# A change to a kernel

A Trainium2 kernel in raw Bass for eight cores. Each change is traced through the code before it is run; then its result is given, and at the end why.

## The inputs

From the reference program:

~~~python
kernel_name = 'mk_flamingo_gated_d1_seqx_r8_2c33f2'
~~~

The reference program's inputs, by name, type and shape, before any split over the cores:

~~~text
x: float32 [128, 64, 128]
ctx_1024: float32 [128, 64, 128]
mask_BxS2_ff1: float32 [128, 64]
g_xattn: float32 [1]
g_ffn: float32 [1]
L0_xattn_wq: float32 [128, 128]
L0_xattn_bq: float32 [128]
L0_xattn_wk: float32 [128, 128]
L0_xattn_bk: float32 [128]
L0_xattn_wv: float32 [128, 128]
L0_xattn_bv: float32 [128]
L0_ffn_gate_w: float32 [16, 128]
L0_ffn_expert_bias: float32 [16]
L0_ffn_w1: float32 [16, 128, 128]
L0_ffn_w2: float32 [16, 128, 128]
L0_ffn_w3: float32 [16, 128, 128]
L0_ffn_sw1: float32 [128, 128]
L0_ffn_sw2: float32 [128, 128]
L0_ffn_sw3: float32 [128, 128]
~~~

## The kernel

This version passes the check below. Parts that the changes do not touch are left out, as marked.

~~~python
from contextlib import ExitStack
import numpy as np
import concourse.bass as bass
from concourse import mybir
F32 = mybir.dt.float32
F32R = mybir.dt.float32r
F16 = mybir.dt.float16
U32 = mybir.dt.uint32
ALU = mybir.AluOpType
ACT = mybir.ActivationFunctionType
AX_X = mybir.AxisListType.X
CORES = 8
BATCH_ALL, SEQ, DIM = 128, 64, 128
HEADS, DH = 16, 8
EXPERTS, TOP_K = 16, 4
BATCH = BATCH_ALL // CORES
TOKENS = BATCH * SEQ
TILES = TOKENS // 128
QT = 256
QB, QTILES = QT // SEQ, QT // 128
QUARTERS = TOKENS // QT
PROJ = ((0, 1), (1, 2), (2, 4))
CHUNKS = ((0, 2), (2, 4))
GROUPS, GH = 4, 4
PAIRS = HEADS // 2
TERMS = 3
SROWS = TERMS * 32 + 2
KROWS = SROWS + 2
VCOLS = 2 * DH + 1
STEPS = EXPERTS + 1
RING = 4
GATE_GROUPS = ((0, 1), (1, 3), (3, 7), (7, 11), (11, EXPERTS))
WARM = 7
SHIFT = 16.0
SHIFT_PAIR = float(np.full(2, SHIFT, np.float16).view(np.float32)[0])
SCALE = float(1.0 / np.sqrt(DH))
EPS = 1e-5
NEVER = 1e30
PIECES = ((0, 3), (3, 8), (8, 13), (13, STEPS))
PACK_A = {"wk3": GROUPS * 96, "bk3": GROUPS, "ident": 128}
PACK_B = {"wq3": GROUPS * 96, "wv": DIM, "bq3": GROUPS, "head": GH, "tanh_in": 2, "bv": DIM, "ebias": EXPERTS,
          "ids": EXPERTS, "gateT": EXPERTS, "wq": DIM, "wk": DIM, "bq": 1, "bk": 1}
def attend(q, fill):
    def ahead(step, quarter, *batches):
        if quarter >= QUARTERS:
            return []
        return [(step, quarter * QB + b) for b in batches] if batches else [(step, quarter)]
    n = 2 * QTILES * q
    early = q > 0
    third = ahead("scores", q + 1, 2) + ahead("max", q + 1, 2)
    fourth = ahead("scores", q + 1, 3) + ahead("max", q + 1, 3)
    slots = [[("st", n), ("st", n + 1)],
             [("st", n + 2)] + ahead("scores", q + 1, 0, 1) if q == 1 else third + [("st", n + 2)],
             ([("st", n + 3)] + third + fourth if q == 1 else fourth + [("st", n + 3)]) + ahead("neg", q + 1) + [("pv", n)],
             ahead("maxT", q + 1) + (ahead("diag", q + 2) if early else []),
             [("pv", n + 1), ("norm", 2 * q)],
             [("pv", n + 2)] + (ahead("scores", q + 2, 0) if early else []),
             [("pv", n + 3)] + (ahead("scores", q + 2, 1) if early else ahead("diag", q + 2)) +
             ([("norm", 2 * q + 1)] if q + 1 < QUARTERS else []),
             ahead("max", q + 2, 0, 1)]
    if q == 0:
        slots[2:4] = [fourth + [("st", n + 3)] + ahead("neg", q + 1), ahead("maxT", q + 1) + [("pv", n)]]
    if q == CHUNKS[0][1]:
        slots[1:4] = [third + fourth + ahead("neg", q + 1), [("st", n + 2)] + ahead("maxT", q + 1) + [("st", n + 3)], [("pv", n)]]
        slots[5:] = []
    return [step for i, slot in enumerate(slots) for step in slot + fill.get(i, [])]
def schedule():
    s = [("ln1_stats", 0), ("ln1_scale", 0), ("k_fast", 0), ("xT", 0), ("ln1_stats", 1), ("q_fast", 0), ("diag", 0)]
    s += [("q_slow", 1), ("k_slow", 1), ("q_rest", 1), ("k_rest", 1), ("q_stack", 1), ("k_stack", 1), ("scores", 0)]
    s += [("scores", 1), ("w_high", 0), ("w_rest", 0), ("max", 0), ("max", 1), ("scores", 2), ("scores", 3)]
    s += [("w_high", 1), ("w_rest", 1), ("w_high", 2), ("w_rest", 2), ("k_slow", 2), ("max", 2), ("max", 3)]
    s += [("neg", 0), ("maxT", 0), ("ln1_scale", 1), ("k_rest", 2), ("small", 0), ("v", 0), ("v_sum", 0), ("xT", 1)]
    s += [("q_slow", 2), ("v_split", 0), ("diag", 1), ("q_rest", 2)]
    s += attend(0, {0: [("scores", 4), ("scores", 5), ("max", 4), ("max", 5)],
                    3: [("q_stack", 2), ("k_stack", 2), ("v", 1), ("v_sum", 1)], 5: [("v_split", 1)], 6: [("w2_load", 0)]})
    s += attend(1, {2: [("v", 2)], 3: [("v_sum", 2), ("w2_high", 0), ("v_split", 2), ("ln2_stats", 0), ("w2_high", 1),
                                       ("w2_high", 2)]})
    s += attend(2, {1: [("ln2_stats", 1), ("w2_rest", 0), ("w2_rest", 1), ("w2_rest", 2)],
                    2: [("ln2_scale", 0), ("ln2_scale", 1)],
                    3: [("x2T", 0), ("x2T", 1), ("x2_rest", 0), ("x2_rest", 1)]})
    s += attend(3, {0: [("logits", 0)] + [("router", 0, part) for part in range(6)], 1: [("pv", 10), ("pv", 11)],
                    2: [("w_high", 3), ("gexp", 0), ("silu_table", 0), ("up", 0, 0), ("router", 0, 6), ("router", 0, 7)],
                    3: [("norm", 5), ("up", 0, 1), ("gateT", 0)], 5: [("up", 1, 0)]})
    table = {(0, 0): [("w_rest", 3)], (0, 1): [("w2_high", 3), ("norm", TILES - 1), ("ln2_stats", 2)],
             (0, 2): [("ln2_scale", 2), ("ln2_stats", 3)], (0, 3): [("ln2_scale", 3), ("w2_rest", 3)],
             (0, 4): [("x2T", 2)], (0, 5): [("x2_rest", 2), ("x2T", 3)], (0, 6): [("x2_rest", 3)],
             (0, 8): [("logits", 1), ("router", 1, 0), ("router", 1, 1)], (0, 9): [("router", 1, 2), ("router", 1, 3)],
             (0, 10): [("router", 1, 4)], (0, 11): [("router", 1, 5)],
             (0, 12): [("gexp", 1), ("router", 1, 6), ("router", 1, 7)], (0, 15): [("gateT", 1)],
             (1, 4): [("y", 0)], (1, 6): [("out", 0)]}
    for c in range(len(CHUNKS)):
        for step in range(STEPS):
            s += table.get((c, step), []) + [("ffn", c, step)]
    return s + [("downs", 1), ("y", 1), ("out", 1)]
def after(eng, sem, count):
    if count > 0:
        eng.wait_ge(sem, count)
def build(nc, x, ctxT, mask, pack_a, pack_b, w1T, w2T, w3T, out):
    with ExitStack() as ctx:
        def sb(name, shape, dt=F32):
            return ctx.enter_context(nc.sbuf_tensor(name, shape, dt))
        def sem(name):
            return ctx.enter_context(nc.semaphore(name))
        def sems(name, n):
            return [sem(f"{name}{i}") for i in range(n)]
        x_t = x.rearrange("b s d -> (b s) d").rearrange("(t p) d -> p t d", p=128)
        out_t = out.rearrange("b s d -> (b s) d").rearrange("(t p) d -> p t d", p=128)
        mask_scr = nc.dram_tensor("mask_scr", [2, TOKENS], F16, kind="Internal").ap()
        q_scr, k_scr = (nc.dram_tensor(n, [128, 2, TOKENS], F16, kind="Internal").ap() for n in ("q_scr", "k_scr"))
        gate_scr = nc.dram_tensor("gate_scr", [EXPERTS, TOKENS], F32, kind="Internal").ap()
        pack_a_s, pack_b_s = sb("pack_a_s", list(pack_a.shape)), sb("pack_b_s", list(pack_b.shape))
        const = {}
        for pack, widths in ((pack_a_s, PACK_A), (pack_b_s, PACK_B)):
            at = 0
            for name, width in widths.items():
                const[name] = pack[:, at:at + width]
                at += width
        wk3, bk3, ident = (const[n] for n in PACK_A)
        wq3, wv, bq3, head, tanh_in, bv, ebias, ids, gateT, wq, wk, bq, bk = (const[n] for n in PACK_B)
        id16 = sb("id16", [128, 128], F16)
        tanh_s, bv_s = sb("tanh_s", [128, 2]), sb("bv_s", [128, DIM])
        mask_s = sb("mask_s", [BATCH, SEQ])
        mask_h, mask_l = sb("mask_h", [BATCH, SEQ], F16), sb("mask_l", [BATCH, SEQ], F16)
        gate_hl = sb("gate_hl", [128, 2 * EXPERTS], F32R)
        warm = sb("warm", [128, 2])
        bearer = sb("bearer", [128, 1])
        w1_h, w1_l, w3_h, w3_l = (sb(n, [128, STEPS, 128], F32R) for n in ("w1_h", "w1_l", "w3_h", "w3_l"))
        w2_h, w2_l = (sb(n, [128, STEPS, 128], F32R) for n in ("w2_h", "w2_l"))
        x_s, xn, x1 = (sb(n, [128, TILES, DIM]) for n in ("x_s", "xn", "x1"))
        att, x2, out_s = x1, xn, x_s
        st, mv = sb("st", [128, 2, TILES, 6]), sb("mv", [128, 2, TILES, 2])
        ve, rs, mhalf = sb("ve", [128, 2, TILES]), sb("rs", [128, 2, TILES]), sb("mhalf", [128, TILES])
        neg_mean, shift = sb("neg_mean", [128, TILES]), sb("shift", [128, TILES])
        ctx_s, xnT = sb("ctx_s", [128, TOKENS]), sb("xnT", [128, TOKENS])
        LATE = TOKENS - QT * PROJ[0][1]
        q_hl, k_hl = (sb(n, [128, 2, LATE], F16) for n in ("q_hl", "k_hl"))
        q_h, q_l, k_h, k_l = q_hl[:, 0, :], q_hl[:, 1, :], k_hl[:, 0, :], k_hl[:, 1, :]
        q_stack, k_stack = (sb(n, [KROWS, GROUPS, TOKENS], F16) for n in ("q_stack", "k_stack"))
        q_diag = sb("q_diag", [KROWS, 2 * QB, GROUPS, GH, SEQ], F16)
        v_s = sb("v_s", [128, TILES, DIM])
        v_h, v_l = (sb(n, [128, TILES, PAIRS, 2 * VCOLS], F16) for n in ("v_h", "v_l"))
        row_max = sb("row_max", [128, BATCH, GROUPS, 2])
        neg_max = sb("neg_max", [128, QUARTERS, 2, QB * GROUPS * 2], F16)
        maxT_s = sb("maxT_s", [2 * QB * GROUPS * 2, QUARTERS, 128], F16)
        probs, probs_h, probs_l = (sb(n, [128, RING, 512], dt)
                                   for n, dt in (("probs", F32), ("probs_h", F16), ("probs_l", F16)))
        prob, prob_h, prob_l = ([m[:, i, :] for i in range(RING)] for m in (probs, probs_h, probs_l))
        inv_sum = sb("inv_sum", [128, TILES, PAIRS, 2])
        x2_h, x2_l = sb("x2_h", [128, TOKENS], F32R), sb("x2_l", [128, TOKENS], F32R)
        lg, biased, chosen, masked, shifted, gexp, gate = (
            sb(n, [128, TILES, EXPERTS]) for n in ("lg", "biased", "chosen", "masked", "shifted", "gexp", "gate"))
        top8, top8_at = sb("top8", [128, TILES, 8]), sb("top8_at", [128, TILES, 8], U32)
        top_at = sb("top_at", [128, TILES, 8])
        hit = sb("hit", [128, TOP_K, TILES, EXPERTS])
        top, gsum, ginv = (sb(n, [128, TILES]) for n in ("top", "gsum", "ginv"))
        gateTr = xnT[0:EXPERTS, :]
        CH = QT * max(b - a for a, b in CHUNKS)
        gated_hid = prob[2:4]
        silu, hid = ([m[:, 2 * i:2 * i + 2, :].rearrange("p r n -> p (r n)").bitcast(F32) for i in range(2)]
                          for m in (probs_l, probs_h))
        u_h, u_l = ([sb(f"{n}{i}", [128, CH], F32R) for i in range(3)] for n in ("u_h", "u_l"))
        gate_b = sb("gate_b", [128, EXPERTS, CH])
        STAGED = 3 * STEPS * 128
        staged = gate_b.rearrange("p e t -> p (e t)")[:, EXPERTS * CH - STAGED:]
        w1_in, w3_in, w2_in = (staged[:, i * STEPS * 128:(i + 1) * STEPS * 128].rearrange("p (e i) -> p e i", i=128)
                               for i in range(3))
        yT = v_s.rearrange("p t d -> p (t d)")[:, 0:CH]
        bank = [ctx.enter_context(nc.psum_tensor(f"bank{i}", [128, 512], F32)) for i in range(8)]
        H1, H3, Y, O, W, M = (0, 1), (2, 4), (3, 5), 4, (5, 6), 7
        K_BANKS = (0, 1, 2, 3)
        Q_BANKS = (4, 5, 6, 0)
        KEY_BANKS = (None, 7, 4)
        V_BANKS = (3, 2, 2)
        X2_BANKS = (2, 7, 5, 6)
        OUT_BANKS = (6, 7)
        def out_bank(t):
            return Y[0] if t % 2 else O
        d_pack_a, d_pack_b, d_mask, d_mask_scr, d_mask_k = (
            sem(n) for n in ("d_pack_a", "d_pack_b", "d_mask", "d_mask_scr", "d_mask_k"))
        d_x, d_ctx, d_out = sems("d_x", len(CHUNKS)), sems("d_ctx", len(PROJ)), sem("d_out")
        d_w1, d_w3, d_w2 = sems("d_w1_", len(PIECES)), sems("d_w3_", len(PIECES)), sem("d_w2")
        d_q_scr, d_q, d_k_scr, d_k = sem("d_q_scr"), sem("d_q"), sem("d_k_scr"), sem("d_k")
        d_max, d_scr = sems("d_max", QUARTERS), sem("d_scr")
        d_gate = sems("d_gate", len(GATE_GROUPS))
        c_tanh, c_mask, c_id16, c_gate, c_bv = (
            sem(f"c_{n}") for n in ("tanh", "mask", "id16", "gate", "bv"))
        z_stack, z_v, z_ones = sem("z_stack"), sem("z_v"), sem("z_ones")
        w_hi, w_lo, w2_hi, w2_lo = (sem(n) for n in ("w_hi", "w_lo", "w2_hi", "w2_lo"))
        ln_stats, ln_mv, ln_ve, ln_rs, ln_neg, ln_shift, ln1_xn, ln2_x2 = (
            sem(f"ln_{n}") for n in ("stats", "mv", "ve", "rs", "neg", "shift", "xn", "x2"))
        z_half, z_warm = sem("z_half"), sem("z_warm")
        xT_t, xT_c = sem("xT_t"), sem("xT_c")
        k3_mm, k3_hi, k3_lo, q3_mm, q3_hi, q3_lo = (
            sem(n) for n in ("k3_mm", "k3_hi", "k3_lo", "q3_mm", "q3_hi", "q3_lo"))
        q_mm, q_hi, q_lo, k_mm, k_hi, k_lo = (sem(n) for n in ("q_mm", "q_hi", "q_lo", "k_mm", "k_hi", "k_lo"))
        v_mm, v_sum, v_hi, v_lo = (sem(n) for n in ("v_mm", "v_sum", "v_hi", "v_lo"))
        q_diagd, s_mm, s_max, s_neg, s_negl, m_t, m_c = (
            sem(f"a_{n}") for n in ("q_diagd", "s_mm", "s_max", "s_neg", "s_negl", "m_t", "m_c"))
        st_mm, p_exp, p_lo, pv_mm, o_inv, o_norm, x1_add = (
            sem(f"a_{n}") for n in ("st_mm", "p_exp", "p_lo", "pv_mm", "o_inv", "o_norm", "x1_add"))
        x2_t, x2_hi, x2_lo, lg_mm, r_chain, r_exp, g_done, g_t, g_c = (
# ... lines 202 to 205 left out
        STACK = TERMS * 16
        LAST = STEPS * len(CHUNKS) - 1
        ROUTER, ROUTER_EXP = 13, 11
        def tiles(part):
            return range(part[0] * QTILES, part[1] * QTILES)
        def tile_slice(part):
            return slice(part[0] * QTILES, part[1] * QTILES)
        def cols(part):
            return slice(part[0] * QT, part[1] * QT)
        def width(part):
            return QT * (part[1] - part[0])
        def late(part):
            return slice(cols(part).start - width(PROJ[0]), cols(part).stop - width(PROJ[0]))
        def proj_of(q):
            return next(i for i, (a, b) in enumerate(PROJ) if a <= q < b)
        def chunk_of(q):
            return next(i for i, (a, b) in enumerate(CHUNKS) if a <= q < b)
        def expert(f):
            c, s = divmod(f, STEPS)
            return s - 1 if c == 0 else (s + 1) % STEPS - 1
        def gated_ready(eng, f):
            if expert(f) < 0:
                eng.wait_ge(f_hid, f + 1)
            else:
                eng.wait_ge(f_gated, gated(f + 1))
        def probs_done(eng, f):
            if f < 2:
                eng.wait_ge(pv_mm, 2 * TILES - RING + 2 * f + 2)
                eng.wait_ge(p_lo, 2 * TILES - 1 + f)
        def gated(f):
            return sum(expert(i) >= 0 for i in range(f))
        def v_view(m, t, b):
            return m[64 * b:64 * b + 64, t, :, b * VCOLS:b * VCOLS + 2 * DH]
        def v_rows(t, b):
            return v_s[64 * b:64 * b + 64, t, :].rearrange("p t (a d) -> p t a d", a=PAIRS)
        def half_tiles(c, half):
            a = CHUNKS[c][0] * QTILES + half * QTILES
            return slice(a, a + QTILES)
        def diag_slot(q):
            return slice(q % 2 * QB, q % 2 * QB + QB)
        def stack_batches(q):
            return q_stack[0:SROWS, :, q * QT:(q + 1) * QT].rearrange("r g (b n) -> r b g n", n=SEQ)
        def spread_maxima(eng, q):
            eng.wait_ge(m_c, q + 1)
            eng.dma_start(
                q_diag[SROWS:KROWS, diag_slot(q), :, :, :].rearrange("h b g (a j) s -> h (b g a) (j s)", j=2),
                maxT_s[:, q, :]).then_inc(d_max[q], 16)
        block = ctx.enter_context(nc.Block())
        @block.sync
        def _(sp):
            def load_x(i):
                sp.dma_start(x_s[:, tile_slice(CHUNKS[i]), :], x_t[:, tile_slice(CHUNKS[i]), :]).then_inc(d_x[i], 16)
            def load_ctx(i):
                sp.dma_start(ctx_s[:, cols(PROJ[i])], ctxT[:, cols(PROJ[i])]).then_inc(d_ctx[i], 16)
            def load_weights(n):
                a, b = PIECES[n]
                for w_in, w, landed in ((w1_in, w1T, d_w1[n]), (w3_in, w3T, d_w3[n])):
                    sp.dma_start(w_in[:, a:b, :], w.rearrange("p (e i) -> p e i", i=128)[:, a:b, :]).then_inc(landed, 16)
# ... lines 264 to 273 left out
            sp.wait_ge(d_mask_scr, 32)
            sp.wait_ge(z_stack, 2)
            sp.dma_start(k_stack[TERMS * 32:SROWS, :, :],
                         mask_scr.unsqueeze(1).to_broadcast([2, GROUPS, TOKENS])).then_inc(d_mask_k, 16)
            load_ctx(2)
            load_weights(2)
            load_weights(3)
            for step, n, *more in schedule():
                if step in ("q_rest", "k_rest"):
                    done, through, both, scr = (
                        (q_lo, d_q_scr, q_hl, q_scr) if step == "q_rest" else (k_lo, d_k_scr, k_hl, k_scr))
                    sp.wait_ge(done, n)
                    sp.dma_start(scr[:, :, cols(PROJ[n])], both[:, :, late(PROJ[n])]).then_inc(through, 16)
                if step in ("q_stack", "k_stack"):
                    through, landed, stack, scr, terms = (
                        (d_q_scr, d_q, q_stack, q_scr, (0, 0, 1)) if step == "q_stack" else
                        (d_k_scr, d_k, k_stack, k_scr, (0, 1, 0)))
                    at = cols(PROJ[n])
                    sp.wait_ge(through, 16 * n)
                    for r, part in enumerate(terms):
                        sp.dma_start(stack[32 * r:32 * r + 32, :, at],
                                     scr[:, part, at].rearrange("(g p) n -> p g n", p=32)).then_inc(landed, 16)
                if step == "maxT" and n > 1:
                    spread_maxima(sp, n)
                if step == "w2_load":
                    sp.wait_ge(d_max[1], 16)
                    sp.dma_start(w2_in[:, :, :], w2T.rearrange("p (e i) -> p e i", i=128)).then_inc(d_w2, 16)
# ... lines 301 to 321 left out
        def _(pe):
            frees = {}
            def take(i, semaphore, count):
                if i in frees:
                    pe.wait_ge(*frees[i])
                frees[i] = (semaphore, count)
                return bank[i]
# ... lines 329 to 359 left out
            for step, n, *more in schedule():
# ... lines 361 to 366 left out
                if step == "q_fast":
                    pe.wait_ge(d_pack_b, 16)
                    pe.wait_ge(xT_c, 1)
                    for g in range(GROUPS):
                        pe.matmul(take(Q_BANKS[g], q3_lo, g + 1)[0:96, 0:width(PROJ[0])], wq3[:, 96 * g:96 * g + 96],
                                  xnT[:, cols(PROJ[0])], start=True, stop=True).then_inc(q3_mm, 1)
                if step == "xT":
                    pe.wait_ge(d_pack_a, 16)
                    pe.wait_ge(ln1_xn, n + 1)
                    dst = take(M, xT_c, n + 1)
                    for i, t in enumerate(tiles(CHUNKS[n])):
                        last = pe.transpose(dst[:, i * 128:(i + 1) * 128], xn[:, t, :], ident)
                    last.then_inc(xT_t, 1)
                if step == "q_slow":
                    pe.wait_ge(xT_c, chunk_of(PROJ[n][0]) + 1)
                    pe.matmul(take(H3[0], q_lo, n)[:, 0:width(PROJ[n])], wq, xnT[:, cols(PROJ[n])],
                              start=True, stop=True).then_inc(q_mm, 1)
                if step == "k_slow":
                    pe.wait_ge(d_ctx[n], 16)
                    pe.matmul(take(KEY_BANKS[n], k_lo, n)[:, 0:width(PROJ[n])], wk, ctx_s[:, cols(PROJ[n])],
                              start=True, stop=True).then_inc(k_mm, 1)
                if step == "v":
                    dst = take(V_BANKS[n], v_sum, n + 1)
                    for i, t in enumerate(tiles(PROJ[n])):
                        last = pe.matmul(dst[:, i * 128:(i + 1) * 128], ctx_s[:, t * 128:(t + 1) * 128], wv,
                                         start=True, stop=True)
                    last.then_inc(v_mm, 1)
                if step == "scores":
                    pe.wait_ge(q_diagd, n // QB + 1)
                    pe.wait_ge(d_mask_k, 16)
# ... lines 397 to 401 left out
                    for g in range(GROUPS):
                        for jp in range(2):
                            at = (2 * g + jp) * SEQ
                            last = pe.matmul(dst[:, at:at + SEQ], q_diag[0:SROWS, n % (2 * QB), g, 2 * jp:2 * jp + 2, :],
                                             k_stack[0:SROWS, g, n * SEQ:(n + 1) * SEQ], start=True, stop=True)
                    last.then_inc(s_mm, 1)
                if step == "maxT":
                    pe.wait_ge(s_negl, n + 1)
                    pe.wait_ge(c_id16, 1)
                    pe.transpose(take(M, m_c, n + 1)[0:64, 0:64].bitcast(F16),
                                 neg_max[:, n, :, :].rearrange("p h r -> p (h r)"), id16[:, :]).then_inc(m_t, 1)
                if step == "st":
# ... lines 414 to 416 left out
                    for gg in range(2):
                        g = 2 * half + gg
                        for bb in range(2):
                            b = 2 * t + bb
                            last = pe.matmul(dst[64 * bb:64 * bb + 64, gg * 256:(gg + 1) * 256],
                                             k_stack[:, g, b * SEQ:(b + 1) * SEQ], q_diag[:, b % (2 * QB), g, :, :],
                                             start=True, stop=True)
                    last.then_inc(st_mm, 1)
# ... lines 425 to 448 left out
                if step == "logits":
                    pe.wait_ge(x2_lo, CHUNKS[n][1])
                    pe.wait_ge(c_gate, 2)
                    logits = take(M, r_chain, ROUTER * n + 1)
                    for i, t in enumerate(tiles(CHUNKS[n])):
                        dst = logits[:, 2 * i * EXPERTS:2 * (i + 1) * EXPERTS]
                        tok = slice(t * 128, (t + 1) * 128)
# ... lines 456 to 458 left out
                if step == "gateT":
                    pe.wait_ge(g_done, n + 1)
                    dst = take(M, g_c, n + 1)
                    for i, t in enumerate(tiles(CHUNKS[n])):
                        last = pe.transpose(dst[0:EXPERTS, i * 128:(i + 1) * 128], gate[:, t, :], ident)
                    last.then_inc(g_t, 1)
# ... lines 465 to 479 left out
                if step == "out":
                    for half, i in enumerate(OUT_BANKS):
                        pe.wait_ge(y_c, 2 * n + half + 1)
                        dst = take(i, y_out, 2 * n + half + 1)
# ... lines 484 to 488 left out
        def _(act):
# ... lines 490 to 493 left out
            def round_u(f):
                gated_ready(act, f)
                after(act, w2_mm, f - 2)
                act.activation(u_h[f % 3][:, :], gated_hid[f % 2][:, :], ACT.Copy).then_inc(f_uh, 1)
            for step, n, *more in schedule():
                if step == "k_fast":
                    act.wait_ge(d_pack_a, 16)
                    for g in range(GROUPS):
                        act.wait_ge(k3_mm, g + 1)
                        act.activation(k_stack[0:96, g, cols(PROJ[0])], bank[K_BANKS[g]][0:96, 0:width(PROJ[0])],
                                       ACT.Identity, bias=bk3[0:96, g:g + 1]).then_inc(k3_hi, 1)
                if step == "xT":
                    act.wait_ge(xT_t, n + 1)
                    act.activation(xnT[:, cols(CHUNKS[n])], bank[M][:, :], ACT.Copy).then_inc(xT_c, 1)
                if step == "v_split":
                    part = PROJ[n]
                    act.wait_ge(z_v, 2)
                    act.wait_ge(v_sum, n + 1)
                    for b in range(2):
                        last = act.activation(v_view(v_h, tile_slice(part), b), v_rows(tile_slice(part), b), ACT.Copy)
                    last.then_inc(v_hi, 1)
                if step == "q_fast":
                    act.wait_ge(d_pack_b, 16)
                    for g in range(GROUPS):
                        act.wait_ge(q3_mm, g + 1)
                        act.activation(q_stack[0:96, g, cols(PROJ[0])], bank[Q_BANKS[g]][0:96, 0:width(PROJ[0])],
                                       ACT.Identity, bias=bq3[0:96, g:g + 1]).then_inc(q3_hi, 1)
                    act.activation(tanh_s[:, :], tanh_in, ACT.Tanh).then_inc(c_tanh, 1)
                if step == "w_high":
                    at = slice(*PIECES[n])
                    for w_in, hi, landed in ((w1_in, w1_h, d_w1[n]), (w3_in, w3_h, d_w3[n])):
                        act.wait_ge(landed, 16)
                        act.activation(hi[:, at, :], w_in[:, at, :], ACT.Copy).then_inc(w_hi, 1)
                if step == "w2_high":
                    at = slice(*PIECES[n])
                    act.wait_ge(d_w2, 16)
                    act.activation(w2_h[:, at, :], w2_in[:, at, :], ACT.Copy).then_inc(w2_hi, 1)
                if step in ("q_slow", "k_slow"):
                    mm, i, hi, bias, done = (
                        (q_mm, H3[0], q_h, bq, q_hi) if step == "q_slow" else (k_mm, KEY_BANKS[n], k_h, bk, k_hi))
                    act.wait_ge(mm, n)
                    act.activation(hi[:, late(PROJ[n])], bank[i][:, 0:width(PROJ[n])], ACT.Identity,
                                   bias=bias).then_inc(done, 1)
                if step == "maxT":
                    act.wait_ge(m_t, n + 1)
                    act.activation(maxT_s[:, n, :], bank[M][0:64, 0:64].bitcast(F16), ACT.Copy).then_inc(m_c, 1)
# ... lines 540 to 587 left out
        def _(dve):
# ... lines 589 to 604 left out
            def normalise(part):
                dve.wait_ge(ln_rs, n_ln[0])
                for t in tiles(part):
                    last = dve.tensor_scalar(xn[:, t, :], x_s[:, t, :], mv[:, 0, t, 0:1], rs[:, 0, t:t + 1],
                                             ALU.subtract, ALU.mult)
                last.then_inc(ln1_xn, 1)
            n_chain = [0]
            def router(c, part):
                ts, nt = tile_slice(CHUNKS[c]), len(tiles(CHUNKS[c]))
                def link(ins):
                    ins.then_inc(r_chain, 1)
                    n_chain[0] += 1
                    dve.wait_ge(r_chain, n_chain[0])
                def over_tokens(a):
                    return a.unsqueeze(1).to_broadcast([128, nt, EXPERTS])
                def over_experts(a):
                    return a.unsqueeze(2).to_broadcast([128, nt, EXPERTS])
# ... lines 622 to 627 left out
                elif part == 1:
                    dve.memset(bearer[:, 0:1], 0.0)
                    for t in tiles(CHUNKS[c]):
                        last = dve.max(top8[:, t, :], biased[:, t, :])
                    link(last)
                elif part == 2:
# ... lines 634 to 647 left out
                elif part == 5:
                    link(dve.tensor_tensor(masked[:, ts, :], masked[:, ts, :], lg[:, ts, :], ALU.add))
                    link(dve.tensor_reduce(top[:, ts], masked[:, ts, :], AX_X, ALU.max))
                    link(dve.scalar_tensor_tensor(shifted[:, ts, :], masked[:, ts, :], -1.0 if c else 0.0,
                                                  over_experts(top[:, ts]), ALU.add, ALU.subtract))
# ... lines 653 to 662 left out
            def rest_u(f):
                dve.wait_ge(f_uh, f + 1)
                dve.tensor_tensor(u_l[f % 3][:, :], gated_hid[f % 2][:, :], u_h[f % 3][:, :].bitcast(F32),
                                  ALU.subtract).then_inc(f_ul, 1)
            for step, n, *more in schedule():
                if step == "k_fast":
# ... lines 669 to 676 left out
                    for g in range(GROUPS):
                        at = k_stack[32:64, g, cols(PROJ[0])]
                        dve.wait_ge(k3_hi, g + 1)
                        dve.scalar_tensor_tensor(at, bank[K_BANKS[g]][32:64, 0:width(PROJ[0])], bk3[32:64, g:g + 1], at,
                                                 ALU.add, ALU.subtract).then_inc(k3_lo, 1)
                if step == "ln1_stats":
                    dve.wait_ge(d_x[n], 16)
                    statistics(0, CHUNKS[n], x_s)
                if step == "ln1_scale":
                    normalise(CHUNKS[n])
                if step == "w2_rest":
                    at = slice(*PIECES[n])
                    dve.wait_ge(w2_hi, n + 1)
                    dve.tensor_tensor(w2_l[:, at, :], w2_in[:, at, :], w2_h[:, at, :].bitcast(F32),
                                      ALU.subtract).then_inc(w2_lo, 1)
                if step == "v_sum":
                    part = PROJ[n]
                    dve.wait_ge(v_mm, n + 1)
                    dve.wait_ge(c_bv, 1)
                    dve.scalar_tensor_tensor(
                        v_s[:, tile_slice(part), :], bank[V_BANKS[n]][:, 0:width(part)].rearrange("p (t d) -> p t d", d=DIM),
                        tanh_s[:, 0:1], bv_s[:, :].unsqueeze(1).to_broadcast([128, len(tiles(part)), DIM]),
                        ALU.mult, ALU.add).then_inc(v_sum, 1)
                if step == "q_fast":
                    dve.wait_ge(d_pack_b, 16)
                    for g in range(GROUPS):
                        at = q_stack[64:96, g, cols(PROJ[0])]
                        dve.wait_ge(q3_hi, g + 1)
                        dve.scalar_tensor_tensor(at, bank[Q_BANKS[g]][64:96, 0:width(PROJ[0])], bq3[64:96, g:g + 1], at,
                                                 ALU.add, ALU.subtract).then_inc(q3_lo, 1)
                if step in ("q_rest", "k_rest"):
                    hi_done, i, lo, hi, bias, done = (
                        (q_hi, H3[0], q_l, q_h, bq, q_lo) if step == "q_rest" else (k_hi, KEY_BANKS[n], k_l, k_h, bk, k_lo))
                    at = late(PROJ[n])
                    dve.wait_ge(hi_done, n)
                    dve.scalar_tensor_tensor(lo[:, at], bank[i][:, 0:width(PROJ[n])], bias, hi[:, at], ALU.add,
                                             ALU.subtract).then_inc(done, 1)
                if step == "diag":
                    if n < PROJ[0][1]:
                        dve.wait_ge(q3_lo, GROUPS)
                    else:
                        dve.wait_ge(d_q, STACK * proj_of(n))
                    dve.wait_ge(z_stack, 1)
                    after(dve, st_mm, 2 * QTILES * (n - 1))
                    for j in range(GH):
                        last = dve.tensor_scalar(q_diag[0:SROWS, diag_slot(n), :, j, :], stack_batches(n),
                                                 head[0:SROWS, j:j + 1], None, ALU.mult)
                    last.then_inc(q_diagd, 1)
                if step == "small":
                    dve.wait_ge(z_v, 2)
                    for b in range(2):
                        at = b * VCOLS + 2 * DH
                        last = dve.memset(v_h[64 * b:64 * b + 64, :, :, at:at + 1], 1.0)
                    last.then_inc(z_ones, 1)
                    dve.wait_ge(d_pack_b, 16)
                    dve.tensor_copy(gate_hl[:, 0:EXPERTS], gateT).then_inc(c_gate, 1)
                    dve.wait_ge(c_gate, 1)
                    dve.tensor_tensor(gate_hl[:, EXPERTS:], gateT, gate_hl[:, 0:EXPERTS].bitcast(F32),
                                      ALU.subtract).then_inc(c_gate, 1)
                    dve.wait_ge(c_tanh, 1)
                    dve.tensor_scalar(bv_s[:, :], bv, tanh_s[:, 0:1], None, ALU.mult).then_inc(c_bv, 1)
                if step == "max":
                    dve.wait_ge(s_mm, n + 1)
                    dve.tensor_reduce(row_max[:, n, :, :], bank[W[n % 2]].rearrange("p (g a n) -> p g a n", g=GROUPS, a=2),
                                      AX_X, ALU.max).then_inc(s_max, 1)
                if step == "neg":
                    rows = row_max[:, n * QB:(n + 1) * QB, :, :].rearrange("p b g a -> p (b g a)")
                    dve.wait_ge(s_max, QB * (n + 1))
                    dve.tensor_scalar(neg_max[:, n, 0, :], rows, -1.0 / SHIFT, None, ALU.mult).then_inc(s_neg, 1)
                    dve.wait_ge(s_neg, n + 1)
                    dve.scalar_tensor_tensor(neg_max[:, n, 1, :], rows, -1.0 / SHIFT, neg_max[:, n, 0, :],
                                             ALU.mult, ALU.subtract).then_inc(s_negl, 1)
                if step == "norm":
                    o = bank[out_bank(n)][:, 0:PAIRS * 2 * VCOLS].rearrange("p (a b c) -> p a b c", a=PAIRS, b=2)
                    dve.wait_ge(pv_mm, 2 * n + 2)
                    dve.reciprocal(inv_sum[:, n, :, :], o[:, :, :, 2 * DH]).then_inc(o_inv, 1)
                    dve.wait_ge(o_inv, n + 1)
                    for j in range(2):
                        rows = slice(64 * j, 64 * j + 64)
                        for b in range(2):
                            dst = att[64 * b:64 * b + 64, n, :].rearrange("p (a j d) -> p a j d", a=PAIRS, j=2)
                            last = dve.tensor_tensor(
                                dst[:, :, j, :], o[rows, :, b, j * DH:(j + 1) * DH],
                                inv_sum[rows, n, :, b].unsqueeze(2).to_broadcast([64, PAIRS, DH]), ALU.mult)
                    last.then_inc(o_norm, 1)
                if step == "ln2_stats":
                    dve.wait_ge(x1_add, QTILES * (n + 1))
                    statistics(1, (n, n + 1), x1)
                    ts = tile_slice((n, n + 1))
                    dve.tensor_scalar(neg_mean[:, ts], mv[:, 1, ts, 0], -1.0, None, ALU.mult).then_inc(ln_neg, 1)
                if step == "x2_rest":
                    dve.wait_ge(x2_hi, n + 1)
                    at = slice(n * QT, (n + 1) * QT)
                    dve.tensor_tensor(x2_l[:, at], bank[X2_BANKS[n]][:, 0:QT], x2_h[:, at].bitcast(F32), ALU.subtract).then_inc(x2_lo, 1)
                if step == "router":
                    router(n, more[0])
                if step == "ffn":
                    s, = more
                    f = STEPS * n + s
                    probs_done(dve, f)
                    dve.wait_ge(h3_mm, f + 1)
                    dve.wait_ge(f_silu, f + 1)
                    if expert(f) < 0:
                        after(dve, f_ul, f - 1)
                        dst = gated_hid[f % 2]
                    else:
                        after(dve, f_gated, gated(f - 1))
                        dst = hid[f % 2]
                    dve.tensor_tensor(dst[:, :], silu[f % 2][:, :], bank[H3[f % 2]][:, :], ALU.mult).then_inc(f_hid, 1)
                    if f > 0:
                        rest_u(f - 1)
                if step == "downs":
                    rest_u(LAST)
                if step == "out":
                    for half, i in enumerate(OUT_BANKS):
                        at = half_tiles(n, half)
                        dve.wait_ge(y_t, 2 * n + half + 1)
                        dve.tensor_tensor(out_s[:, at, :], bank[i][:, 0:QT].rearrange("p (t d) -> p t d", d=DIM),
                                          x1[:, at, :], ALU.add).then_inc(y_out, 1)
        @block.gpsimd
        def _(pool):
            for m in (v_l, v_h):
                pool.memset(m.rearrange("p t a c -> p (t a c)").bitcast(F32), 0.0).then_inc(z_v, 1)
            pool.memset(mhalf[:, :], -0.5).then_inc(z_half, 1)
            pool.wait_ge(z_half, 1)
            n_ln = [0]
            def inverse_deviation(which, part):
                ts = tile_slice(part)
                n_ln[0] += 1
                pool.wait_ge(ln_ve, n_ln[0])
                pool.tensor_tensor(rs[:, which, ts], ve[:, which, ts], mhalf[:, 0:len(tiles(part))],
                                   ALU.pow).then_inc(ln_rs, 1)
            for step, n, *more in schedule():
                if step == "ln1_stats":
                    inverse_deviation(0, CHUNKS[n])
                if step == "ln2_stats":
                    inverse_deviation(1, (n, n + 1))
                    ts = tile_slice((n, n + 1))
                    pool.wait_ge(ln_rs, n_ln[0])
                    pool.wait_ge(ln_neg, n + 1)
                    pool.tensor_tensor(shift[:, ts], neg_mean[:, ts], rs[:, 1, ts], ALU.mult).then_inc(ln_shift, 1)
                if step == "xT" and n == 0:
                    pool.wait_ge(d_pack_a, 16)
                    pool.tensor_copy(id16[:, :], ident).then_inc(c_id16, 1)
                    pool.wait_ge(c_id16, 1)
                    for i, m in enumerate((q_stack, k_stack)):
                        pool.memset(m[TERMS * 32:KROWS, :, :].rearrange("r g t -> r (g t)").bitcast(F32),
                                    SHIFT_PAIR).then_inc(z_stack, 1)
                        pool.wait_ge(z_stack, i + 1)
                if step == "v_split":
                    at = tile_slice(PROJ[n])
                    pool.wait_ge(v_hi, n + 1)
                    for b in range(2):
                        pool.tensor_tensor(v_view(v_l, at, b), v_rows(at, b), v_view(v_h, at, b),
                                           ALU.subtract).then_inc(v_lo, 1)
                        pool.wait_ge(v_lo, 2 * n + b + 1)
                if step == "w_rest":
                    at = slice(*PIECES[n])
                    for i, (w_in, hi, lo) in enumerate(((w1_in, w1_h, w1_l), (w3_in, w3_h, w3_l))):
                        pool.wait_ge(w_hi, 2 * n + i + 1)
                        pool.tensor_tensor(lo[:, at, :], w_in[:, at, :], hi[:, at, :].bitcast(F32),
                                           ALU.subtract).then_inc(w_lo, 1)
                if step == "st":
                    pool.wait_ge(p_exp, n + 1)
                    after(pool, pv_mm, n + 1 - RING)
                    pool.tensor_tensor(prob_l[n % RING][:, :], prob[n % RING][:, :], prob_h[n % RING][:, :],
                                       ALU.subtract).then_inc(p_lo, 1)
                if step == "norm":
                    pool.wait_ge(o_norm, n + 1)
                    pool.tensor_tensor(x1[:, n, :], x_s[:, n, :], att[:, n, :], ALU.add).then_inc(x1_add, 1)
                if step == "ffn" and expert(STEPS * n + more[0]) >= 0:
                    f = STEPS * n + more[0]
                    e = expert(f)
                    for experts, landed in zip(GATE_GROUPS, d_gate):
                        if e == experts[0]:
                            pool.wait_ge(landed, 16 * (n + 1))
                    probs_done(pool, f)
                    pool.wait_ge(f_hid, f + 1)
                    after(pool, f_ul, f - 1)
                    pool.tensor_tensor(gated_hid[f % 2][:, :], hid[f % 2][:, :], gate_b[:, e, :], ALU.mult).then_inc(f_gated, 1)
def kernel(x, ctx_1024, mask_BxS2_ff1, g_xattn, g_ffn, L0_xattn_wq, L0_xattn_bq, L0_xattn_wk, L0_xattn_bk,
           L0_xattn_wv, L0_xattn_bv, L0_ffn_gate_w, L0_ffn_expert_bias, L0_ffn_w1, L0_ffn_w2, L0_ffn_w3,
           L0_ffn_sw1, L0_ffn_sw2, L0_ffn_sw3):
    import concourse.bacc as bacc
    from concourse.bass_utils import run_bass_kernel_spmd
    def turned(w, shared_w):
        w = np.concatenate([np.asarray(shared_w)[None], np.asarray(w)], 0)
        return w.transpose(2, 0, 1).reshape(w.shape[2], -1)
    def threefold(a):
        a = np.asarray(a).reshape(-1, GROUPS, 1, 32)
        return np.broadcast_to(a, (a.shape[0], GROUPS, TERMS, 32)).reshape(a.shape[0], -1)
    def spread(a):
        a = np.asarray(a).reshape(1, -1)
        return np.broadcast_to(a, (128, a.shape[1]))
    def padded(a):
        return np.concatenate([a, np.zeros((128 - a.shape[0], a.shape[1]), np.float32)], 0)
    rows = np.arange(SROWS)
    head_rows = np.where(rows[:, None] < 32 * TERMS, rows[:, None] % 32 // DH == np.arange(GH), True)
    parts = {
        "ident": np.eye(128, dtype=np.float32),
        "wk3": threefold(np.asarray(L0_xattn_wk).T), "wq3": threefold(np.asarray(L0_xattn_wq).T),
        "bk3": padded(threefold(np.asarray(L0_xattn_bk)[None]).reshape(GROUPS, -1).T),
        "bq3": padded(threefold(np.asarray(L0_xattn_bq)[None]).reshape(GROUPS, -1).T),
        "wq": np.asarray(L0_xattn_wq).T, "wk": np.asarray(L0_xattn_wk).T, "wv": np.asarray(L0_xattn_wv).T,
        "bq": np.asarray(L0_xattn_bq).reshape(DIM, 1), "bk": np.asarray(L0_xattn_bk).reshape(DIM, 1),
        "bv": spread(L0_xattn_bv), "ebias": spread(L0_ffn_expert_bias),
        "tanh_in": np.concatenate([spread(g_xattn), spread(g_ffn)], 1),
        "head": padded(head_rows.astype(np.float32)), "ids": spread(np.arange(EXPERTS, dtype=np.float32)),
        "gateT": np.asarray(L0_ffn_gate_w).T,
    }
    shared = {
        "pack_a": np.concatenate([parts[n] for n in PACK_A], 1),
        "pack_b": np.concatenate([parts[n] for n in PACK_B], 1),
        "w1T": turned(L0_ffn_w1, L0_ffn_sw1), "w2T": turned(L0_ffn_w2, L0_ffn_sw2),
        "w3T": turned(L0_ffn_w3, L0_ffn_sw3),
    }
    x, ctx_1024, mask = (np.asarray(a) for a in (x, ctx_1024, mask_BxS2_ff1))
    feeds = []
    for c in range(CORES):
        mine = slice(c * BATCH, (c + 1) * BATCH)
        own = {"x": x[mine], "ctxT": ctx_1024[mine].reshape(TOKENS, DIM).T, "mask": mask[mine]}
        feeds.append({name: np.ascontiguousarray(a) for name, a in {**own, **shared}.items()})
    nc = bacc.Bacc("TRN2", target_bir_lowering=False, num_devices=1)
    args = {name: nc.dram_tensor(f"in_{name}", a.shape, mybir.dt.from_np(a.dtype), kind="ExternalInput").ap()
            for name, a in feeds[0].items()}
    out = nc.dram_tensor("out_dram", (BATCH, SEQ, DIM), F32, kind="ExternalOutput").ap()
    build(nc, out=out, **args)
    arrays = [{f"in_{name}": a for name, a in f.items()} for f in feeds]
    r = run_bass_kernel_spmd(nc, arrays, core_ids=list(range(CORES)))
    return np.concatenate([r.results[c]["out_dram"] for c in range(CORES)], axis=0)
~~~

## The check

Each version is built for the chip and then run in the instruction-level simulator with its race detector on. The run must end, and the outputs must be finite and agree with the reference within bounds. A version can fail by a data race, a semaphore race, a deadlock, NaN or inf, wrong values, a read of memory that it has not written, or a refusal by the build. The simulator fills memory that was never written with NaN and refuses most reads of bytes that still belong to an earlier tile.

## Change 1, to the kernel above

~~~diff
--- before.py
+++ after.py
@@ -67,13 +67,13 @@
 def schedule():
     s = [("ln1_stats", 0), ("ln1_scale", 0), ("k_fast", 0), ("xT", 0), ("ln1_stats", 1), ("q_fast", 0), ("diag", 0)]
     s += [("q_slow", 1), ("k_slow", 1), ("q_rest", 1), ("k_rest", 1), ("q_stack", 1), ("k_stack", 1), ("scores", 0)]
-    s += [("scores", 1), ("w_high", 0), ("w_rest", 0), ("max", 0), ("max", 1), ("scores", 2), ("scores", 3)]
-    s += [("w_high", 1), ("w_rest", 1), ("w_high", 2), ("w_rest", 2), ("k_slow", 2), ("max", 2), ("max", 3)]
-    s += [("neg", 0), ("maxT", 0), ("ln1_scale", 1), ("k_rest", 2), ("small", 0), ("v", 0), ("v_sum", 0), ("xT", 1)]
+    s += [("scores", 1), ("w_high", 0), ("max", 0), ("max", 1), ("scores", 2), ("scores", 3)]
+    s += [("w_high", 1), ("w_high", 2), ("k_slow", 2), ("max", 2), ("max", 3)]
+    s += [("neg", 0), ("maxT", 0), ("w_rest", 0), ("ln1_scale", 1), ("k_rest", 2), ("small", 0), ("v", 0), ("v_sum", 0), ("xT", 1)]
     s += [("q_slow", 2), ("v_split", 0), ("diag", 1), ("q_rest", 2)]
     s += attend(0, {0: [("scores", 4), ("scores", 5), ("max", 4), ("max", 5)],
-                    3: [("q_stack", 2), ("k_stack", 2), ("v", 1), ("v_sum", 1)], 5: [("v_split", 1)], 6: [("w2_load", 0)]})
-    s += attend(1, {2: [("v", 2)], 3: [("v_sum", 2), ("w2_high", 0), ("v_split", 2), ("ln2_stats", 0), ("w2_high", 1),
+                    3: [("q_stack", 2), ("k_stack", 2), ("v", 1), ("v_sum", 1)], 5: [("v_split", 1)], 6: [("w2_load", 0), ("w_rest", 1)]})
+    s += attend(1, {0: [("w_rest", 2)], 2: [("v", 2)], 3: [("v_sum", 2), ("w2_high", 0), ("v_split", 2), ("ln2_stats", 0), ("w2_high", 1),
                                        ("w2_high", 2)]})
     s += attend(2, {1: [("ln2_stats", 1), ("w2_rest", 0), ("w2_rest", 1), ("w2_rest", 2)],
                     2: [("ln2_scale", 0), ("ln2_scale", 1)],
@@ -799,6 +799,10 @@
                 pool.memset(m.rearrange("p t a c -> p (t a c)").bitcast(F32), 0.0).then_inc(z_v, 1)
             pool.memset(mhalf[:, :], -0.5).then_inc(z_half, 1)
             pool.wait_ge(z_half, 1)
+            for i, m in enumerate((q_stack, k_stack)):
+                pool.memset(m[TERMS * 32:KROWS, :, :].rearrange("r g t -> r (g t)").bitcast(F32),
+                            SHIFT_PAIR).then_inc(z_stack, 1)
+                pool.wait_ge(z_stack, i + 1)
             n_ln = [0]
             def inverse_deviation(which, part):
                 ts = tile_slice(part)
@@ -818,11 +822,6 @@
                 if step == "xT" and n == 0:
                     pool.wait_ge(d_pack_a, 16)
                     pool.tensor_copy(id16[:, :], ident).then_inc(c_id16, 1)
-                    pool.wait_ge(c_id16, 1)
-                    for i, m in enumerate((q_stack, k_stack)):
-                        pool.memset(m[TERMS * 32:KROWS, :, :].rearrange("r g t -> r (g t)").bitcast(F32),
-                                    SHIFT_PAIR).then_inc(z_stack, 1)
-                        pool.wait_ge(z_stack, i + 1)
                 if step == "v_split":
                     at = tile_slice(PROJ[n])
                     pool.wait_ge(v_hi, n + 1)
~~~

### Trace

1. The hunks, in order.
 - Schedule, preamble: `("w_rest", 0)` moves from before `("max", 0)` to after `("maxT", 0)`; `("w_rest", 1)` and `("w_rest", 2)` leave the preamble. Touched: w1_in, w3_in, w1_h, w3_h, w1_l, w3_l, semaphores w_hi and w_lo.
 - `attend(0, ...)`: fill 6 gains `("w_rest", 1)` after `("w2_load", 0)`.
 - `attend(1, ...)`: a new fill key 0 holds `("w_rest", 2)`.
 - Pool prologue: the two memsets of rows 96 to 99 of q_stack and k_stack, with `z_stack` increments and waits, now follow `pool.wait_ge(z_half, 1)`.
 - Pool `xT` branch: the same memsets go, together with `pool.wait_ge(c_id16, 1)`.

2. Which engines see the moved schedule entries? In the printed code only Pool has a branch `if step == "w_rest"`. Act's `w_high` entries keep their mutual order and their place relative to all other Act entries. Some stretches of SP, PE, Act and DVE are left out, so a branch there cannot be excluded by sight; the printed Pool branch does the whole subtraction and increments w_lo.

3. Do the new entries land in real slots? For q=0, `slots` starts with eight members, and `slots[2:4]` is replaced by two, so eight remain. Index 6 holds `("pv", 3)`, `diag` 2 and `("norm", 1)`; then w2_load and w_rest 1 follow. For q=1 index 0 is `("st", 4), ("st", 5)` and then w_rest 2. All four pieces occur once: 0, 1, 2, and 3 unchanged at table entry (0, 0).

4. Pool order now: ln1_stats 0, id16, ln1_stats 1, w_rest 0, v_split 0, st 0 to 3 with v_split 1 and norms 0 and 1 among them, w_rest 1, st 4, st 5, w_rest 2, and later w_rest 3. The wait is `pool.wait_ge(w_hi, 2 * n + i + 1)`: 1 and 2 for n=0, 3 and 4 for n=1, 5 and 6 for n=2, 7 and 8 for n=3. Act increments w_hi twice a piece in order 0, 1, 2, 3, so each threshold names the right write. w_lo ends at 2, 4, 6, 8 after the pieces as before, so a count in an unseen consumer means the same piece.

5. Can a moved w_rest form a cycle? w_rest 0 needs w_high 0, which needs d_w1[0] and d_w3[0]. w_high 1 and 2 stand in Act's preamble before `("maxT", 0)`. SP issues `load_weights(2)` after waiting d_mask_scr 32 and z_stack 2, and z_stack now comes from Pool's prologue with no dependence on any load. Act reaches w_high 2 after k_fast, xT 0, q_fast and q_slow/k_slow 1; none of these needs a Pool step later than ln1_stats 0 in the printed lines. Thus w_rest 1 and 2 wait only on work already reachable. No cycle appears.

6. Does the delay starve a consumer that Pool needs? The first printed `up` entry is `("up", 0, 0)` in attend(3). The PE lines of `up` are left out. Pool reaches w_rest 2 in attend(1), far ahead of that, and w_rest 3 has not moved. The st entries before w_rest 1 need p_exp, which belongs to attention and precedes the FFN entries. Closed.

7. Could a delayed read of staged weights meet a later writer? `staged` takes the last 3*17*128 = 6528 of gate_b's 8192 floats and begins at 1664. w1_in, w3_in and w2_in are 2176 floats each: 1664 to 3839, 3840 to 6015, 6016 to 8191. w_rest reads the first two. `w2_load` writes only the third, so its wait on `d_max[1]` need not cover w_rest.

8. The other writer is the gate load into gate_b; experts from 3 on (from float 1536) cover the staged weights. Its issue lines are left out. Still, might it have relied on w_rest being early? Gate values for chunk 0 need ln2 on tiles 0 to 3, hence `x1_add` through norm 3. Pool runs norm 3 in attend(1) slot 6, after w_rest 2 in slot 0. The data path therefore still places pieces 0 to 2 ahead in Pool's queue, though the Trainium skill says consecutive Pool instructions are not a barrier between Q7 cores. Completion rests on w_lo, whose counts have not changed, and piece 3, which runs latest of all, stays where it was. Nothing printed shows a lost order.

9. Are the sources w1_h and w3_h, and the destinations w1_l and w3_l, reused? Each is its own `sb` tensor; no alias of them is printed. Each piece writes its own slice and every operand starts at partition 0, so the missing self-wait between w_rest instructions is harmless.

10. Now the stack memsets. TERMS*32 = 96, SROWS = 98, KROWS = 100; rows 96 to 99, 4 * 1024 fp16 per partition viewed as 2048 fp32, memset by Pool in SBUF. The operands are identical to the removed ones. Who else writes there? Act's q_fast and k_fast write rows 0:96; DVE writes 32:64 and 64:96; the stack DMAs write `32 * r:32 * r + 32` for r up to 2. All are disjoint from 96 to 99.

11. The overlapping writer is SP's mask broadcast into `k_stack[TERMS * 32:SROWS]`. It follows `sp.wait_ge(z_stack, 2)`, which the second memset alone can satisfy, since Pool waits z_stack 1 before issuing it. PE scores then wait `d_mask_k`, and that chain also covers rows 98 and 99 of k_stack for `st`. DVE's diag waits `z_stack` 1, the q_stack memset. Moving the memsets earlier keeps every one of these waits, and both tensors are unaliased, so no older reader exists.

12. What did the removed `pool.wait_ge(c_id16, 1)` guard? Printed reads of id16 are PE's maxT transpose, which has its own `pe.wait_ge(c_id16, 1)`. The following Pool work is the rs power, which waits ln_ve and touches neither id16 nor ident. With one increment of c_id16, no other producer can meet that wait.

13. Prologue neighbours: the v_l, v_h and mhalf memsets precede and share no bytes with the stacks. `mhalf` is still awaited before its use. n_ln is still defined before `inverse_deviation` is called. z_v still reaches 2 before v_split and `small`.

14. Weighing: no fault was found in the printed lines. The riskiest new access is the later w_rest read of w1_in and w3_in against the gate load; steps 7 and 8 place it before norm 3 in the queue, with unchanged w_lo counts for completion. The early k_stack memset is closed by `sp.wait_ge(z_stack, 2)`. The forecast is that the version passes, with the unseen gate-load and up waits as the remaining doubt.

Verdict before the run: it passes the check (chance of passing: 93 in 100).

### Result

The version passed the check. It also gave the right result on a Trainium2 chip.

## Why change 1 passed

A near version failed with a data race:

~~~text
RaceCondition: Serialization hazard (Pool instruction with Q7 core 0 writing SBUF partitions 96-111 then Pool instruction with Q7 core 6 writing SBUF partitions 96-111): the earlier instruction is Pool instruction #9 and engine Pool is only synchronized with Pool instructions through #7 when the current instruction issues; two Q7 cores both reading, or both writing, the same 16 SBUF partitions at the same time can corrupt data and hang the Pool engine (seen on trn2 hardware). Make the Pool engine wait for the earlier instruction's completion before it issues the current one.
Earlier instruction:
[cut]
~~~

From that version to this one:

~~~diff
--- before.py
+++ after.py
@@ -800,7 +800,8 @@
             pool.memset(mhalf[:, :], -0.5).then_inc(z_half, 1)
             pool.wait_ge(z_half, 1)
-            for m in (q_stack, k_stack):
+            for i, m in enumerate((q_stack, k_stack)):
                 pool.memset(m[TERMS * 32:KROWS, :, :].rearrange("r g t -> r (g t)").bitcast(F32),
                             SHIFT_PAIR).then_inc(z_stack, 1)
+                pool.wait_ge(z_stack, i + 1)
             n_ln = [0]
             def inverse_deviation(which, part):
~~~

The place where it could most easily break is the moved memsets of `m[TERMS * 32:KROWS, :, :]`, which start at partition 96. In a Pool compute instruction the Q7 cores are counted from the operand's start partition, so core 0 serves partitions 96-111 there, as the race message shows. A Pool operand starting at partition 0 gives those partitions to core 6. The GPSIMD page adds that consecutive Pool instructions are no barrier between cores.

Before the memsets, `pool.wait_ge(z_half, 1)` waits for the `mhalf` memset, as `pool.wait_ge(c_id16, 1)` waited for the `id16` copy at the old place. After them, `pool.wait_ge(z_stack, i + 1)` ends at 2, so both have completed before Pool's next full-width write.

The near version lacks only that wait (and the `enumerate` for it). Its message shows core 0, then core 6, writing partitions 96-111, with instruction #9 unawaited. The later one is likely the first `pool.tensor_tensor(rs[:, which, ts], ...)`: its `ln_ve` wait is not on `z_stack`, and the message's instruction text is cut.

The moved `w_rest` entries keep `w_hi` order and stay ahead of norm 3 in Pool's queue.

The trace in hindsight. The forecast was right; steps 2 to 9 carried the schedule half, and steps 10 and 11 the memset bytes and SP's wait. Step 14 is false: "The early k_stack memset is closed by `sp.wait_ge(z_stack, 2)`". That line holds SP; Pool's later writes are held by `pool.wait_ge(z_stack, i + 1)`, whose last value is 2. Step 4 is wrong in a detail: `v_split` 1 and norms 0 and 1 come after `st` 3 in Pool's order, not among `st` 0 to 3; `w_rest` 1 still follows them all. Steps 12 and 13 left a gap: the removed `c_id16` wait was tested only for readers of `id16`, and prologue neighbours only for shared bytes, so the change of Q7 core on partitions 96-111 was missed. Steps 2, 6 and 8 rested partly on left-out lines (`up`, the gate load); the pass settles those doubts for this check, and the right chip result agrees.

To carry over. When a Pool instruction starting at a non-zero partition is moved, check that Pool itself waits for completion on both sides wherever its neighbours have another Q7 core also reading, or also writing, the same 16 partitions, even if no bytes are shared.
